# A change to a kernel

A Trainium2 kernel in raw Bass. Each change is traced through the code before it is run; then its result is given, and at the end why.

## The inputs

The reference program's inputs, by name, type and shape:

~~~text
x: float32 [625, 256]
src: int32 [10000]
dst: int32 [10000]
edge_type_16: int32 [10000]
edge_weight: float32 [10000]
edge_weight1: float32 [10000, 1]
node_vec: float32 [625]
L0_gnn_W0: float32 [512, 256]
L0_gnn_b0: float32 [256]
L0_gnn_W1: float32 [512, 256]
L0_gnn_b1: float32 [256]
L0_gnn_W2: float32 [512, 256]
L0_gnn_b2: float32 [256]
L0_gnn_Wf: float32 [1024, 256]
L0_gnn_bf: float32 [256]
L1_gnn_weight: float32 [16, 256, 256]
L1_gnn_gate_weight: float32 [16, 256, 1]
L2_gnn_Wp: float32 [128, 256]
L2_gnn_bp: float32 [128]
L2_gnn_W1: float32 [256, 128]
L2_gnn_b1: float32 [256]
L2_gnn_W2: float32 [256, 128]
L2_gnn_b2: float32 [256]
L3_gnn_gat_w: float32 [256, 256]
L3_gnn_gat_a_src: float32 [4, 64]
L3_gnn_gat_a_tgt: float32 [4, 64]
L3_gnn_gat_b: float32 [256]
L3_gnn_ln_local_g: float32 [256]
L3_gnn_ln_local_b: float32 [256]
L3_gnn_ln_global_g: float32 [256]
L3_gnn_ln_global_b: float32 [256]
L3_gnn_ln2_g: float32 [256]
L3_gnn_ln2_b: float32 [256]
L3_gnn_in_proj_w: float32 [512, 256]
L3_gnn_conv_w: float32 [256, 4]
L3_gnn_conv_b: float32 [256]
L3_gnn_x_proj_w: float32 [48, 256]
L3_gnn_dt_proj_w: float32 [256, 16]
L3_gnn_dt_proj_b: float32 [256]
L3_gnn_A_log: float32 [256, 16]
L3_gnn_D_param: float32 [256]
L3_gnn_out_proj_w: float32 [256, 256]
L3_gnn_wl: float32 [256, 256]
L3_gnn_wg: float32 [256, 256]
L3_gnn_ff1_w: float32 [512, 256]
L3_gnn_ff1_b: float32 [512]
L3_gnn_ff2_w: float32 [256, 512]
L3_gnn_ff2_b: float32 [256]
~~~

## The kernel

This version passes the check below. Parts that the changes do not touch are left out, as marked.

~~~python
from contextlib import ExitStack
import numpy as np
import concourse.bass as bass
from concourse import mybir
ALU = mybir.AluOpType
ACT = mybir.ActivationFunctionType
F32 = mybir.dt.float32
F16 = mybir.dt.float16
BF16 = mybir.dt.bfloat16
I32 = mybir.dt.int32
AX_X = mybir.AxisListType.X
ds = bass.ds
N = 625
T = 125
NT = N // T
E = 10000
ET = E // T
D = 256
C = D // 128
R = 16
Q = 128
NH, FH = 4, 64
NS = 16
RK = 16
DB = RK + 2 * NS
K4 = 4
EPS = 1e-5
BANK = 512
FAR = -1.0e30
PC = {}
# ... lines 31 to 35 left out
PCOLS = at
ROW = {name: i for i, name in enumerate(["bf", "b1", "b2", "a_src", "gat_b", "lnl_g", "lnl_b", "lng_g", "lng_b",
                                         "ln2_g", "ln2_b", "ff2_b"])}
NROW = len(ROW)
WSCALE = 256.0
GT = 4
GROUPS = ET // GT
LOW = NT // 2
UN = 4
RING = 2 * GT
EARLY = 3
X_ROWS = list(range(RK)) * 2 + list(range(RK, DB)) * 3
# ... lines 48 to 54 left out
def pieces(lo, hi):
    out = []
    while lo < hi:
        end = min(hi, (lo // BANK + 1) * BANK)
        out.append((lo, end))
        lo = end
    return out
def gnn_kernel(nc, x_in, edge_int, edge_flt, noise, pcols_in, rows_in, w0_in, w1_in, gw_in, w2_in, w3_in, xw_in, dtw_in,
               out, table):
    ctx = ExitStack()
    with ctx:
        def sb(name, shape, dt=F32):
            return ctx.enter_context(nc.sbuf_tensor(name, shape, dt))
        sems = {}
        def S(name):
            if name not in sems:
                sems[name] = ctx.enter_context(nc.semaphore(name))
            return sems[name]
        ident = sb("ident", [128, 128])
        ones = sb("ones", [128, 1])
        iota = sb("iota", [128, N], F16)
        pcol = sb("pcol", [128, 1])
        ncol = sb("ncol", [128, NT])
# ... lines 78 to 82 left out
        hn = sb("hn", [T, NT, D])
        CT = sb("CT", [T, NT, N])
# ... lines 85 to 100 left out
        half = sb("half", [128, 2])
        atgt = sb("atgt", [128, NH])
        gw_sb = sb("gw_sb", [128, C * R])
        zero = sb("zero", [128, T], F16)
        pick = sb("pick", [128, 2 * NS], BF16)
        span = sb("span", [ET, 2])
        spans = sb("spans", [1, 3, GROUPS])
# ... lines 108 to 110 left out
        PS = ctx.enter_context(nc.psum_tensor("PS", [128, 8 * BANK], F32))
        def a0(lo, n, rows_=128):
            return A0[0:rows_, lo:lo + n]
        def a1(lo, n, rows_=128):
            return A1[0:rows_, lo:lo + n]
        def cut(ap, k):
            return ap.rearrange("p (k n) -> p k n", k=k)
        ohd = A0[0:T, 0:ET * N // 2].bitcast(F16)
        wl0 = [a1(1024 * l, 1024).rearrange("p (k n) -> p k n", k=4) for l in range(3)]
        wf = a1(3072, 2048).rearrange("p (k n) -> p k n", k=8)
        hTs = [cut(a1(5120 + 1250 * l, 1250), C) for l in range(4)]
        g = cut(a1(10120, NT * D, T), NT)
        ohs = A1[0:T, 17025:17025 + RING * N // 2].bitcast(F16).rearrange("p (j n) -> p j n", j=RING)
        tmp = cut(a1(11400, 1250), C)
        idxf = a1(13900, ET, T)
        rcB = a1(12650, N)
        zB = a1(13275, N)
        CTn = cut(a1(13900, NT * N, T), NT)
# ... lines 129 to 135 left out
        GR = 40
        GG = 4
# ... lines 138 to 158 left out
        P = a0(0, 12500, T).rearrange("p (s h n) -> p s h n", s=NT, h=NH)
        V = a0(12500, 5000, T).rearrange("p (j h n) -> p j h n", j=2, h=NH)
# ... lines 161 to 163 left out
        projn = a1(0, NT * NH * 65, T).rearrange("p (s h f) -> p s h f", s=NT, h=NH)
        hl = cut(a1(3378, NT * D, T), NT)
        sa = cut(a1(5938, NT * D, T), NT)
        sb_ = cut(a1(7218, NT * D, T), NT)
        ha = cut(a1(8498, NT * D, T), NT)
        ssrc = small[:, 0:20].rearrange("p (s h) -> p s h", s=NT)
        mx = small[:, 20:25]
        m1 = small[:, 25:26]
        gm = small[:, 26:27]
        den = small[:, 30:50].rearrange("p (s h) -> p s h", s=NT)
        PT = A1[0:T, 7218:7218 + 1563].bitcast(F16)[:, 0:NT * N].rearrange("p (s n) -> p s n", s=NT)
        hn16 = A1[0:T, 8782:8782 + 1280].bitcast(F16).rearrange("p (k s n) -> p k s n", k=2, s=NT)
        xsT = hT
        xcp = cut(a1(18400, 1256), C)
        zT = cut(a0(23125, 1250), C)
        xc = cut(a0(12500, 1250), C)
        dbc = a0(13750, N)
        parts = A0[:, 24632:24632 + 313].bitcast(BF16)[:, 0:N]
        rest = a0(21875, N)
        xw = cut(a0(24375, C * 128), C)
        dt = cut(a0(14375, 1250), C)
        dtx = cut(a0(15625, 1250), C)
        dBx = cut(a0(16875, 1250), 2)
        hs = cut(a0(18125, 1250), 2)
        Cs = cut(a0(19375, 1250), 2)
# ... lines 189 to 201 left out
        def row(name):
            i = ROW[name]
            src = rows_early[:, i:i + 1, :] if i < EARLY else rows_late[:, i - EARLY:i - EARLY + 1, :]
            return src[0:T].to_broadcast([T, NT, D])
        def pc(name, c=0):
            return pcols[:, PC[name] + c:PC[name] + c + 1]
        def W(name, n):
            return w3[:, W3[name]:W3[name] + n]
        def nat(b, s):
            return PS[0:T, b * BANK + s * D:b * BANK + s * D + D]
        def nat_all(b):
            return PS[0:T, b * BANK:b * BANK + NT * D].rearrange("p (s n) -> p s n", s=NT)
        def adjacency(lo, hi):
            return PS[0:T, 128 * lo:128 * hi].rearrange("p (b n) -> p b n", n=128)[:, :, 0:T]
        def squares(flat, lo, hi):
            return flat[:, T * lo:T * hi].rearrange("p (b n) -> p b n", n=T)
        def tr(b, c, rows_=128):
            return PS[0:rows_, (b + 2 * c) * BANK:(b + 2 * c) * BANK + N]
        POOL_TILES, DVE_TILES, P_ORDER = (0, 3), (1, 2, 4), (1, 0, 2, 3, 4)
# ... lines 221 to 238 left out
            def store_rows(r, j):
                sp.wait_ge(S("y_act"), r + 1)
                sp.wait_ge(S("y_dve"), r + 1)
                sp.dma_start(table[ds(r, 1)].rearrange("r (p s) n -> p (r s) n", s=NT),
                             ystage[:, j % 2]).then_inc(S(f"y_stored{j % 2}"), 16)
# ... lines 244 to 263 left out
        def _(pool):
# ... lines 265 to 272 left out
            pool.wait_ge(S("idx_ready"), 1)
            pool.wait_ge(S("table_ready"), 1)
            for t in range(ET):
                if t >= GR:
                    pool.wait_ge(S("lo_ready"), t - GR + 1)
                pool.indirect_dma_start(gath[t % GR], None, table.rearrange("r n f -> (r n) f"),
                                        bass.IndirectOffsetOnAxis(idx[:, t:t + 1], 0)
                                        ).then_inc(S(f"gathered{t % GR // GG}"), 16)
            for s in POOL_TILES:
                pool.wait_ge(S(f"e_exp{s}"), 1)
                pool.tensor_tensor(P[:, s], P[:, s], CT[:, s:s + 1].to_broadcast([T, NH, N]), ALU.mult
                                   ).then_inc(S("p_pool"), 1)
            for n in range(NS):
                for c in range(C):
                    k = C * n + c
                    pool.wait_ge(S("scanned"), k + 1)
                    pool.wait_ge(S("C_ready"), n + 1)
                    if k >= 2:
                        pool.wait_ge(S("y_added"), k - 1)
                    pool.tensor_tensor(hc[:, c], hss[n % 2][:, c], Cs[:, n % 2], ALU.mult).then_inc(S("hc_ready"), 1)
        @block.scalar
        def _(act):
            count = [0]
            def link(ins):
                count[0] += 1
                ins.then_inc(S("act_chain"), 1)
                act.wait_ge(S("act_chain"), count[0])
            def norm_sqrt(k):
                act.wait_ge(S("var_ready"), k)
                act.activation(sd[:, :], ve[:, :], ACT.Sqrt).then_inc(S("std_ready"), 1)
# ... lines 303 to 315 left out
            def relu_transposed(k, dst):
                act.wait_ge(S("tr_done"), k)
                for c in range(C):
                    act.activation(dst[:, c], PS[:, 2 * c * BANK:2 * c * BANK + 640]
                                   .rearrange("p (s n) -> p s n", s=NT)[:, :, 0:T], ACT.Relu
                                   ).then_inc(S("hT_ready"), 1)
# ... lines 322 to 329 left out
            def high_weights(i, j):
                act.wait_ge(S(f"wr_in{j % 4}"), 16 * (i + j // 4 + 1))
                act.activation(w16[j % 4][:, 0], wring[:, j % 4], ACT.Copy, scale=WSCALE
                               ).then_inc(S("whigh_ready"), 1)
            def two_rows(i, j):
                act.wait_ge(S("y_mm"), i * 4 + j + 1)
                if j >= 2 or not isinstance(i, int) or i:
                    act.wait_ge(S(f"y_stored{j % 2}"), 16 * (i * 2 + j // 2))
                for s in range(2):
                    last = act.activation(ystage[:, j % 2, s], nat(3 * (j % 2), s), ACT.Copy,
                                          scale=gate[:, s, ds(i * 4 + j, 1)])
                last.then_inc(S("y_act"), 1)
# ... lines 342 to 390 left out
            def add_source(s):
                if s >= 2:
                    act.wait_ge(S("max_done"), s - 1)
                for h in range(NH):
                    last = act.activation(V[:, s % 2, h], stgt[:, h], ACT.Identity, bias=ssrc[:, s, h:h + 1])
                last.then_inc(S("v_ready"), 1)
# ... lines 397 to 409 left out
            for c in range(C):
                act.wait_ge(S("conv_done"), c + 1)
                act.activation(xc[:, c], xc[:, c], ACT.Silu, bias=pc("conv_b", c)).then_inc(S("xc_ready"), 1)
            act.wait_ge(S("dbc_mm"), 1)
            act.activation(dbc, PS[:, 5 * BANK:5 * BANK + N], ACT.Copy).then_inc(S("dbc_ready"), 1)
            act.activation(parts, PS[:, 5 * BANK:5 * BANK + N], ACT.Copy).then_inc(S("dbc_ready"), 1)
            act.activation(Aneg[:, :, :], pcols[:, PC["A_log"]:PC["A_log"] + C * NS]
                           .rearrange("p (c n) -> p c n", c=C), ACT.Exp).then_inc(S("A_exp"), 1)
            act.wait_ge(S("gm_ready"), 1)
            for s in (0, 1, 3, 2, 4):
                if s == 2:
                    act.wait_ge(S("sp_abs"), 1)
                    act.activation(hs, dBx, ACT.Exp, scale=-1.0).then_inc(S("sp_exp"), 1)
                act.activation(P[:, s], P[:, s], ACT.Exp, bias=gm).then_inc(S(f"e_exp{s}"), 1)
            act.wait_ge(S("sp_w"), 1)
            act.activation(Cs, hc, ACT.Ln).then_inc(S("sp_ln"), 1)
            act.wait_ge(S("attT_mm"), 1)
            act.activation(attT, PS[0:FH + 1, 0:NH * N], ACT.Copy).then_inc(S("attT_ready"), 1)
            act.wait_ge(S("elu_in"), 1)
            act.activation(sb_, sb_, ACT.Exp).then_inc(S("elu_exp"), 1)
            norm_sqrt(5)
            act.wait_ge(S("dt_ready"), 1)
            act.wait_ge(S("A_ready"), 1)
            for n in range(NS):
# ... lines 434 to 440 left out
                if n >= 2:
                    act.wait_ge(S("hc_ready"), C * (n - 1))
                act.activation(Cs[:, n % 2], tr(2, 0), ACT.Copy).then_inc(S("C_ready"), 1)
            act.wait_ge(S("yn_mm"), 1)
            act.activation(yn, nat_all(0), ACT.Copy).then_inc(S("yn_ready"), 1)
            norm_sqrt(6)
            for k, dst in ((5, hlT), (6, haT)):
                act.wait_ge(S("tr_done"), k)
                for c in range(C):
                    act.activation(dst[:, c], PS[:, 2 * c * BANK:2 * c * BANK + 640]
                                   .rearrange("p (s n) -> p s n", s=NT)[:, :, 0:T], ACT.Copy
                                   ).then_inc(S("hT_ready"), 1)
            act.wait_ge(S("g2_mm"), 1)
            act.activation(gt, nat_all(4), ACT.Sigmoid).then_inc(S("gt_ready"), 1)
# ... lines 455 to 464 left out
        def _(pe):
            mm = pe.matmul
            def transposes(src, k):
                for c in range(C):
                    for s in range(NT):
                        last = pe.transpose(PS[:, 2 * c * BANK + 128 * s:2 * c * BANK + 128 * s + T],
                                            src[:, s, 128 * c:128 * c + 128], ident[0:T, 0:T])
                last.then_inc(S("tr_done"), 1)
            def rows_product(bank, lT, r, first):
                for s in range(NT):
                    last = mm(nat(bank, s), lT[:, s * T:s * T + T], r, start=first and s % 2 == 0, stop=False,
                              skip_group_check=True)
                return last
            def wide(out_at, rows_, ops):
                for lo, hi in pieces(out_at, out_at + N):
                    for i, (l, r) in enumerate(ops):
                        last = mm(PS[0:rows_, lo:hi], l, r[:, lo - out_at:hi - out_at],
                                  start=i == 0, stop=i == len(ops) - 1)
                return last
# ... lines 484 to 496 left out
            def for_reached(i, u, add):
                if u == 0:
                    pe.load(reached_regs, reached[0:1, ds(i * UN, UN)])
                reached_reg = reached_regs[(NT + 2) * u:]
                for half_, tiles in enumerate((range(LOW), range(LOW, NT))):
                    with pe.If_ne(reached_reg[NT + half_], 0):
                        for d in tiles:
                            with pe.If_ne(reached_reg[d], 0):
                                add(d)
            def clear(banks, rows_):
                for b in banks:
                    mm(PS[0:T, b * BANK:(b + 1) * BANK], zero[0:T, :], iota[0:T, 0:BANK], start=True, stop=False,
                       skip_group_check=True)
            def close(at_):
                return mm(PS[0:T, at_:at_ + 16], zero[0:T, :], iota[0:T, 0:16], start=False, stop=False,
                          skip_group_check=True)
            def add_edges(i, u, sources):
                def add(d):
                    for j in range(GT):
                        onehot = ohd[:, ds(i * (UN * GT * N) + ((GT * u + j) * N + d * T), T)]
                        for s in range(NT):
                            at_ = d * 128 + s * 640
                            for src_ in sources[j]:
                                mm(PS[0:T, at_:at_ + T], src_[:, s * T:s * T + T], onehot, start=False,
                                   stop=False, skip_group_check=True)
                for_reached(i, u, add)
            pe.wait_ge(S("zero_ready"), 1)
            clear(range(7), T)
            pe.sem_inc(S("ohs_used"), RING)
            with pe.Fori(0, GROUPS // UN) as i:
                for u in range(UN):
                    pe.wait_ge(S("onehots"), 2 * GT * (i * UN + u + 1))
                    add_edges(i, u, [[ohs[:, (GT * u + j) % RING]] for j in range(GT)])
                    close(0).then_inc(S("ohs_used"), GT)
            close(0).then_inc(S("adjacency_done"), 1)
            pe.wait_ge(S("CT_act"), 1)
            pe.wait_ge(S("CT_dve"), 1)
            pe.wait_ge(S("ones_ready"), 1)
            wide(0, 128, [(ones[0:T, :].to_broadcast([T, 128]), CT[:, s]) for s in range(NT)]).then_inc(S("cnt_mm"), 1)
            pe.wait_ge(S("w0_in"), 16)
            pe.wait_ge(S("cnt_used"), 1)
            for l in range(3):
                h, w = hTs[l], wl0[l]
                if l:
                    pe.wait_ge(S("hT_ready"), 2 + C * l)
                for s in range(NT):
                    for c in range(C):
                        last = mm(nat(0, s), h[:, c, s * T:s * T + T], w[:, 2 + c], start=c == 0, stop=c == C - 1)
                last.then_inc(S("g_mm"), 1)
                pe.wait_ge(S("wd_ready"), l + 1)
                pe.wait_ge(S("g_ready"), l + 1)
                pe.wait_ge(S("CTn_ready"), 1)
                for m in range(C):
                    wide((3 + 2 * m) * BANK, 128,
                         [(w[:, c, 128 * m:128 * m + 128], h[:, c]) for c in range(C)] +
                         [(g[:, s, 128 * m:128 * m + 128], CTn[:, s]) for s in range(NT)]
                         ).then_inc(S("pre_mm"), 1)
            pe.wait_ge(S("hT_ready"), 8)
            for s in range(NT):
                for k in range(4 * C):
                    last = mm(nat(0, s), hTs[k // C][:, k % C, s * T:s * T + T], wf[:, k],
                              start=k == 0, stop=k == 4 * C - 1)
            last.then_inc(S("l0_mm_done"), 1)
            pe.wait_ge(S("hn_ready"), 2)
            transposes(hn, 2)
            pe.wait_ge(S("hT_ready"), 10)
            pe.wait_ge(S("params_in"), 64)
            def spread(c, s):
                return hT[:, c].rearrange("p (n s) -> p s n", s=NT)[:, s]
# ... lines 566 to 571 left out
            def relation(i, j, first):
                pe.wait_ge(S("wlow_ready"), i * 4 + j + 1)
                if not first:
                    pe.wait_ge(S("y_act"), i * 4 + j - 1)
                    pe.wait_ge(S("y_dve"), i * 4 + j - 1)
                parts_ = ((0, 0), (0, 1), (1, 0))
                for s in range(NT):
                    for c in range(C):
                        for k, (a, b) in enumerate(parts_):
                            last = mm(nat(3 * (j % 2), s), hT16[:, a, c, s], w16[j][:, b, c],
                                      start=c + k == 0, stop=c + k == C + 1)
                last.then_inc(S("y_mm"), 1)
# ... lines 584 to 587 left out
                    relation(i, j, False)
            pe.wait_ge(S("y_act"), R)
            pe.wait_ge(S("y_dve"), R)
            clear(range(7), T)
            pe.sem_inc(S("wohs_used"), RING)
            with pe.Fori(0, GROUPS // UN) as i:
                for u in range(UN):
                    pe.wait_ge(S("wonehots"), GT * (i * UN + u + 1))
                    add_edges(i, u, [[wohs[(GT * u + j) % RING][:, k] for k in range(2)] for j in range(GT)])
                    close(0).then_inc(S("wohs_used"), GT)
            close(0).then_inc(S("adjacency_done"), 1)
            pe.wait_ge(S("AwT_act"), 1)
            pe.wait_ge(S("AwT_dve"), 1)
            clear(range(3), T)
            pe.sem_inc(S("split_free"), RING)
            with pe.Fori(0, GROUPS // UN) as i:
                for u in range(UN):
                    pe.wait_ge(S("hi_ready"), GT * (i * UN + u + 1))
                    pe.wait_ge(S("lo_ready"), GT * (i * UN + u + 1))
                    def add(d):
                        for j in range(GT):
                            for k in range(2):
                                mm(PS[0:T, d * D:d * D + D],
                                   ohd[:, ds(i * (UN * GT * N) + ((GT * u + j) * N + d * T), T)],
                                   hilo[(GT * u + j) % RING][:, k], start=False, stop=False, skip_group_check=True)
                    for_reached(i, u, add)
                    close(0).then_inc(S("split_free"), GT)
            def along_columns(col):
                for s in range(NT):
                    last = pe.transpose(PS[0:T, 3 * BANK + s * 128:3 * BANK + s * 128 + T],
                                        col[:, s:s + 1].to_broadcast([T, T]), ident[0:T, 0:T])
                last.then_inc(S("keyB_mm"), 1)
# ... lines 620 to 671 left out
            for m in range(2 * C):
                last = wide(2 * m * BANK, 128, [(inw[:, c, 128 * m:128 * m + 128], xsT[:, c]) for c in range(C)])
            last.then_inc(S("in_mm"), 1)
            pe.wait_ge(S("mx_ready"), 1)
            pe.wait_ge(S("xcp_ready"), 2)
            pe.transpose(PS[0:T, 0:T], m1.to_broadcast([T, T]), ident[0:T, 0:T]).then_inc(S("mxT"), 1)
            pe.wait_ge(S("xc_ready"), 2)
            pe.wait_ge(S("zT_ready"), 2)
            pe.wait_ge(S("xw_in"), 16)
            wide(5 * BANK, 128, [(xw[:, c], xc[:, c]) for c in range(C)]).then_inc(S("dbc_mm"), 1)
            pe.wait_ge(S("dbc_ready"), 2)
            for m in range(C):
                last = wide(5 * BANK + N * m, 128, [(dtw[:, 128 * m:128 * m + 128], dbc[0:RK])])
            last.then_inc(S("dt_mm"), 1)
            started = set()
            for k, s in enumerate(P_ORDER):
                if s in POOL_TILES:
                    pe.wait_ge(S("p_pool"), POOL_TILES.index(s) + 1)
# ... lines 690 to 707 left out
            def add_states(n):
                for c in range(C):
                    pe.wait_ge(S("hc_ready"), C * n + c + 1)
                    for lo, hi in pieces(0, N):
                        last = mm(tr(4, c)[:, lo:hi], ident[:, :], hc[:, c, lo:hi],
                                  start=n == 0, stop=n == NS - 1, skip_group_check=True)
                    last.then_inc(S("y_added"), 1)
# ... lines 715 to 766 left out
        def _(dve):
            count = [0]
            def link(ins):
                count[0] += 1
                ins.then_inc(S("dve_chain"), 1)
                dve.wait_ge(S("dve_chain"), count[0])
            def norm(src, dst, k, g=None, b=None, middle=None):
                for s in range(NT):
                    last = dve.bn_stats(st[:, s], src[:, s])
                link(last)
                for s in range(NT):
                    last = dve.bn_aggr(mv[:, s], st[:, s])
                link(last)
                dve.tensor_scalar(ve[:, :], mv[:, :, 1], EPS, None, ALU.add).then_inc(S("var_ready"), 1)
                dve.wait_ge(S("std_ready"), k)
                link(dve.reciprocal(rstd[:, :], sd[:, :]))
                link(dve.tensor_tensor(sd[:, :], rstd[:, :], rstd[:, :], ALU.mult))
                link(dve.tensor_tensor(sd[:, :], sd[:, :], ve[:, :], ALU.mult))
                link(dve.tensor_scalar(sd[:, :], sd[:, :], -0.5, 1.5, ALU.mult, ALU.add))
                link(dve.tensor_tensor(rstd[:, :], rstd[:, :], sd[:, :], ALU.mult))
                for s in range(NT):
                    if g is None:
                        last = dve.tensor_scalar(dst[:, s], src[:, s], mv[:, s, 0:1], rstd[:, s:s + 1],
                                                 ALU.subtract, ALU.mult)
                    else:
                        last = dve.scalar_tensor_tensor(middle[:, s], src[:, s], mv[:, s, 0:1], g[:, s],
                                                        ALU.subtract, ALU.mult)
                if g is not None:
                    link(last)
                    for s in range(NT):
                        last = dve.scalar_tensor_tensor(dst[:, s], middle[:, s], rstd[:, s:s + 1], b[:, s],
                                                        ALU.mult, ALU.add)
                return last
# ... lines 800 to 826 left out
            with dve.Fori(0, ET // RING) as i:
                for j in range(RING):
# ... lines 829 to 832 left out
                    dve.tensor_scalar(ohs[:, j], iota[0:T, :], edgef[:, 0, ds(t, 1)], None, ALU.is_equal
                                      ).then_inc(S("onehots"), 1)
            dve.wait_ge(S("w0_in"), 16)
            for l in range(3):
                dve.tensor_tensor(wl0[l][:, 0:2], wl0[l][:, 0:2], wl0[l][:, 2:4], ALU.subtract
                                  ).then_inc(S("wd_ready"), 1)
            dve.wait_ge(S("adjacency_done"), 1)
            dve.tensor_copy(squares(CTf, 12, 25), adjacency(12, 25)).then_inc(S("CT_dve"), 1)
            dve.wait_ge(S("cnt_mm"), 1)
            link(dve.tensor_scalar(rcB, tr(0, 0), 1.0, None, ALU.max))
            dve.tensor_scalar(zB, tr(0, 0), 1.0, None, ALU.min).then_inc(S("cnt_used"), 1)
            link(dve.reciprocal(rcB, rcB))
            dve.wait_ge(S("CT_dve"), 1)
            dve.tensor_tensor(CTn, CT[:, :, :], A1[0:T, 12650:12650 + N].rearrange("p (s n) -> p s n", s=1)
                              .to_broadcast([T, NT, N]), ALU.mult).then_inc(S("CTn_ready"), 1)
            link(dve.tensor_reduce(deg[:, :], CT[:, :, :], AX_X, ALU.add))
            dve.wait_ge(S("params_in"), 64)
# ... lines 850 to 872 left out
            def low_weights(i, j):
                dve.wait_ge(S("whigh_ready"), i * 4 + j + 1)
                dve.scalar_tensor_tensor(w16[j % 4][:, 1], wring[:, j % 4], WSCALE, w16[j % 4][:, 0],
                                         ALU.mult, ALU.subtract).then_inc(S("wlow_ready"), 1)
            def three_rows(i, j):
                dve.wait_ge(S("y_mm"), i * 4 + j + 1)
                if j >= 2 or not isinstance(i, int) or i:
                    dve.wait_ge(S(f"y_stored{j % 2}"), 16 * (i * 2 + j // 2))
                dve.tensor_tensor(ystage[:, j % 2, 2:5], nat_all(3 * (j % 2))[:, 2:5],
                                  gate[:, 2:5, ds(i * 4 + j, 1)].to_broadcast([T, 3, D]), ALU.mult
                                  ).then_inc(S("y_dve"), 1)
# ... lines 884 to 940 left out
            last.then_inc(S("PT_ready"), 1)
            dve.tensor_scalar(far, CT[:, :, :], 0.0, FAR, ALU.is_equal, ALU.mult).then_inc(S("far_ready"), 1)
            dve.wait_ge(S("rows_late_in"), 16)
            dve.wait_ge(S("projn_ready"), 1)
            sa4 = sa.rearrange("p s (h f) -> p s h f", h=NH)
            asrc = row("a_src").rearrange("p s (h f) -> p s h f", h=NH)
            link(dve.tensor_tensor(sa4, projn[:, :, :, 0:FH], asrc, ALU.mult))
            dve.tensor_reduce(ssrc, sa4, AX_X, ALU.add).then_inc(S("ssrc_ready"), 1)
            dve.memset(xcp[:, :, 0:3], 0.0)
            dve.wait_ge(S("far_ready"), 1)
            for s in range(NT):
                dve.wait_ge(S("v_ready"), s + 1)
                link(dve.scalar_tensor_tensor(P[:, s], V[:, s % 2], 0.2, V[:, s % 2], ALU.mult, ALU.max))
                dve.tensor_tensor_reduce(out=P[:, s], in0=P[:, s],
                                         in1=far[:, s:s + 1].to_broadcast([T, NH, N]), scale=1.0, scalar=-3.0e38,
                                         op0=ALU.add, op1=ALU.max, accum_out=mx[:, s:s + 1]
                                         ).then_inc(S("max_done"), 1)
            dve.wait_ge(S("max_done"), NT)
            dve.tensor_reduce(m1, mx, AX_X, ALU.max).then_inc(S("mx_ready"), 1)
            for c in range(C):
                dve.wait_ge(S("xcp_ready"), c + 1)
                link(dve.tensor_scalar(xc[:, c], xcp[:, c, 0:N], pc("conv_w", K4 * c), None, ALU.mult))
                for k in range(1, K4):
                    last = dve.scalar_tensor_tensor(xc[:, c], xcp[:, c, k:k + N], pc("conv_w", K4 * c + k), xc[:, c],
                                                    ALU.mult, ALU.add)
                    if k < K4 - 1:
                        link(last)
                last.then_inc(S("conv_done"), 1)
                if c == 0:
                    dve.wait_ge(S("mxT"), 1)
                    link(dve.tensor_reduce(gm, PS[0:T, 0:T], AX_X, ALU.max))
                    dve.tensor_scalar(gm, gm, -1.0, None, ALU.mult).then_inc(S("gm_ready"), 1)
            dve.wait_ge(S("A_exp"), 1)
            dve.tensor_scalar(Aneg[:, :, :], Aneg[:, :, :], -1.0, None, ALU.mult).then_inc(S("A_ready"), 1)
            def times_edges(s):
                dve.wait_ge(S(f"e_exp{s}"), 1)
                dve.tensor_tensor(P[:, s], P[:, s], CT[:, s:s + 1].to_broadcast([T, NH, N]), ALU.mult
                                  ).then_inc(S("p_dve"), 1)
            times_edges(DVE_TILES[0])
            dve.wait_ge(S("dt_mm"), 1)
            for c in range(C):
                last = dve.tensor_scalar(dtx[:, c], PS[:, 5 * BANK + N * c:5 * BANK + N * c + N], pc("dt_b", c), None,
                                         ALU.add)
            last.then_inc(S("dt_read"), 1)
            dve.wait_ge(S("dt_read"), 1)
            dve.scalar_tensor_tensor(dBx, dtx, -1.0, dtx, ALU.mult, ALU.max).then_inc(S("sp_abs"), 1)
            link(dve.tensor_scalar(dt, dtx, 0.0, None, ALU.max))
            dve.wait_ge(S("dbc_ready"), 2)
            link(dve.tensor_tensor(rest, dbc, parts, ALU.subtract))
            link(dve.tensor_copy(parts[64:128], rest[64:128]))
# ... lines 991 to 994 left out
            dve.wait_ge(S("sp_exp"), 1)
            dve.tensor_scalar(hc, hs, 1.0, None, ALU.add).then_inc(S("sp_w"), 1)
            dve.wait_ge(S("sp_w"), 1)
            link(dve.scalar_tensor_tensor(dBx, hc, -1.0, hs, ALU.add, ALU.subtract))
# ... lines 999 to 1008 left out
            for s in range(NT):
                last = dve.tensor_tensor(sa4[:, s], att[:, s, :, 0:FH],
                                         den[:, s].rearrange("p (h f) -> p h f", f=1).to_broadcast([T, NH, FH]),
                                         ALU.mult)
            last.then_inc(S("att_used"), 1)
            dve.wait_ge(S("att_used"), 1)
            link(dve.tensor_tensor(sa, sa, hn[:, :, :], ALU.add))
            link(dve.tensor_tensor(sa, sa, row("gat_b"), ALU.add))
            dve.tensor_scalar(sb_, sa, 0.0, None, ALU.min).then_inc(S("elu_in"), 1)
            link(dve.tensor_scalar(sa, sa, 0.0, None, ALU.max))
            dve.wait_ge(S("elu_exp"), 1)
            link(dve.scalar_tensor_tensor(sa, sb_, -1.0, sa, ALU.add, ALU.add))
            norm(sa, hl, 5, row("lnl_g"), row("lnl_b"), hl).then_inc(S("hl_ready"), 1)
            dve.wait_ge(S("dt_ready"), 1)
            def inputs(n, c):
                dve.wait_ge(S("B_mm"), n + 1)
                if n >= 2:
                    dve.wait_ge(S("scanned"), C * (n - 2) + c + 1)
                dve.tensor_tensor(dBxs[n % 2][:, c], dtx[:, c], tr(0, 0), ALU.mult).then_inc(S("B_used"), 1)
            for c in range(C):
                inputs(0, c)
# ... lines 1030 to 1045 left out
            for c in range(C):
                dve.wait_ge(S("y_added"), C * (NS - 1) + c + 1)
                link(dve.scalar_tensor_tensor(xc[:, c], xc[:, c], pc("D", c), tr(4, c), ALU.mult, ALU.add))
                dve.tensor_tensor(xc[:, c], xc[:, c], zT[:, c], ALU.mult).then_inc(S("yT_ready"), 1)
            dve.wait_ge(S("back_mm"), 1)
            dve.tensor_tensor(sa, hn[:, :, :], nat_all(4), ALU.add).then_inc(S("back_used"), 1)
            dve.wait_ge(S("back_used"), 1)
            norm(sa, ha, 6, row("lng_g"), row("lng_b"), ha).then_inc(S("ha_ready"), 1)
            dve.wait_ge(S("ha_ready"), 1)
            link(dve.tensor_tensor(sa, hl, ha, ALU.subtract))
            link(dve.tensor_tensor(x[:, :, :], x[:, :, :], row("ln2_b"), ALU.add))
            dve.wait_ge(S("gt_ready"), 1)
            link(dve.tensor_tensor(sa, sa, gt, ALU.mult))
            dve.tensor_tensor(hf, sa, ha, ALU.add).then_inc(S("hf_ready"), 1)
            dve.wait_ge(S("hf_ready"), 1)
            link(dve.tensor_tensor(sa, hf, row("ff2_b"), ALU.add))
# ... lines 1062 to 1064 left out
def kernel(x, src, dst, edge_type_16, edge_weight, edge_weight1, node_vec, L1_gnn_weight, L1_gnn_gate_weight, **w):
# ... lines 1066 to 1068 left out
    def edges(a):
        return np.asarray(a).reshape(ET, T).T
    def chunks(a):
        a = np.asarray(a)
        return a.reshape(-1, 128, a.shape[1]).transpose(1, 0, 2).reshape(128, -1)
    def vec(name):
        return f[name].reshape(-1, 128).T
# ... lines 1076 to 1099 left out
    args = [nc.dram_tensor("in_" + name, a.shape, mybir.dt.from_np(a.dtype), kind="ExternalInput").ap()
            for name, a in arrays.items()]
    out = nc.dram_tensor("out_x", (N, D), F32, kind="ExternalOutput").ap()
    table = nc.dram_tensor("table", (R, N, D), F32, kind="Internal").ap()
# ... lines 1104 to 1106 left out
~~~

## The check

Each version is built for the chip and then run in the instruction-level simulator with its race detector on. The run must end, and the outputs must be finite and agree with the reference within bounds. A version can fail by a data race, a semaphore race, a deadlock, NaN or inf, wrong values, a read of memory that it has not written, or a refusal by the build. The simulator fills memory that was never written with NaN and refuses most reads of bytes that still belong to an earlier tile.

## Change 1, to the kernel above

~~~diff
--- before.py
+++ after.py
@@ -71,7 +71,7 @@
                 sems[name] = ctx.enter_context(nc.semaphore(name))
             return sems[name]
         ident = sb("ident", [128, 128])
-        ones = sb("ones", [128, 1])
+        ones = sb("ones", [128, 1], F16)
         iota = sb("iota", [128, N], F16)
         pcol = sb("pcol", [128, 1])
         ncol = sb("ncol", [128, NT])
@@ -101,7 +101,7 @@
         half = sb("half", [128, 2])
         atgt = sb("atgt", [128, NH])
         gw_sb = sb("gw_sb", [128, C * R])
-        zero = sb("zero", [128, T], F16)
+        zero = sb("zero", [128, 128], F16)
         pick = sb("pick", [128, 2 * NS], BF16)
         span = sb("span", [ET, 2])
         spans = sb("spans", [1, 3, GROUPS])
@@ -164,7 +164,7 @@
         projn = a1(0, NT * NH * 65, T).rearrange("p (s h f) -> p s h f", s=NT, h=NH)
         hl = cut(a1(3378, NT * D, T), NT)
         sa = cut(a1(5938, NT * D, T), NT)
-        sb_ = cut(a1(7218, NT * D, T), NT)
+        sb_ = hl
         ha = cut(a1(8498, NT * D, T), NT)
         ssrc = small[:, 0:20].rearrange("p (s h) -> p s h", s=NT)
         mx = small[:, 20:25]
@@ -176,13 +176,13 @@
         xsT = hT
         xcp = cut(a1(18400, 1256), C)
         zT = cut(a0(23125, 1250), C)
-        xc = cut(a0(12500, 1250), C)
-        dbc = a0(13750, N)
+        xc = cut(a1(7218, 1250), C)
+        dbc = a1(8498, N)
         parts = A0[:, 24632:24632 + 313].bitcast(BF16)[:, 0:N]
         rest = a0(21875, N)
         xw = cut(a0(24375, C * 128), C)
         dt = cut(a0(14375, 1250), C)
-        dtx = cut(a0(15625, 1250), C)
+        dtx = cut(a1(3378, 1250), C)
         dBx = cut(a0(16875, 1250), 2)
         hs = cut(a0(18125, 1250), 2)
         Cs = cut(a0(19375, 1250), 2)
@@ -282,6 +282,11 @@
                 pool.wait_ge(S(f"e_exp{s}"), 1)
                 pool.tensor_tensor(P[:, s], P[:, s], CT[:, s:s + 1].to_broadcast([T, NH, N]), ALU.mult
                                    ).then_inc(S("p_pool"), 1)
+            pool.wait_ge(S("att_used"), 1)
+            pool.tensor_tensor(sa, sa, hn[:, :, :], ALU.add).then_inc(S("sa_sum"), 1)
+            pool.wait_ge(S("rows_late_in"), 16)
+            pool.wait_ge(S("sa_sum"), 1)
+            pool.tensor_tensor(sa, sa, row("gat_b"), ALU.add).then_inc(S("sa_sum"), 1)
             for n in range(NS):
                 for c in range(C):
                     k = C * n + c
@@ -417,7 +422,7 @@
                            .rearrange("p (c n) -> p c n", c=C), ACT.Exp).then_inc(S("A_exp"), 1)
             act.wait_ge(S("gm_ready"), 1)
             for s in (0, 1, 3, 2, 4):
-                if s == 2:
+                if s == 1:
                     act.wait_ge(S("sp_abs"), 1)
                     act.activation(hs, dBx, ACT.Exp, scale=-1.0).then_inc(S("sp_exp"), 1)
                 act.activation(P[:, s], P[:, s], ACT.Exp, bias=gm).then_inc(S(f"e_exp{s}"), 1)
@@ -425,9 +430,6 @@
             act.activation(Cs, hc, ACT.Ln).then_inc(S("sp_ln"), 1)
             act.wait_ge(S("attT_mm"), 1)
             act.activation(attT, PS[0:FH + 1, 0:NH * N], ACT.Copy).then_inc(S("attT_ready"), 1)
-            act.wait_ge(S("elu_in"), 1)
-            act.activation(sb_, sb_, ACT.Exp).then_inc(S("elu_exp"), 1)
-            norm_sqrt(5)
             act.wait_ge(S("dt_ready"), 1)
             act.wait_ge(S("A_ready"), 1)
             for n in range(NS):
@@ -441,8 +443,11 @@
                 if n >= 2:
                     act.wait_ge(S("hc_ready"), C * (n - 1))
                 act.activation(Cs[:, n % 2], tr(2, 0), ACT.Copy).then_inc(S("C_ready"), 1)
+            act.wait_ge(S("elu_in"), 1)
+            act.activation(sb_, sb_, ACT.Exp).then_inc(S("elu_exp"), 1)
             act.wait_ge(S("yn_mm"), 1)
             act.activation(yn, nat_all(0), ACT.Copy).then_inc(S("yn_ready"), 1)
+            norm_sqrt(5)
             norm_sqrt(6)
             for k, dst in ((5, hlT), (6, haT)):
                 act.wait_ge(S("tr_done"), k)
@@ -503,14 +508,14 @@
                         for d in tiles:
                             with pe.If_ne(reached_reg[d], 0):
                                 add(d)
-            def clear(banks, rows_):
+            def clear(banks):
                 for b in banks:
-                    mm(PS[0:T, b * BANK:(b + 1) * BANK], zero[0:T, :], iota[0:T, 0:BANK], start=True, stop=False,
+                    mm(PS[:, b * BANK:(b + 1) * BANK], zero[0:T, :], iota[0:T, 0:BANK], start=True, stop=False,
                        skip_group_check=True)
             def close(at_):
-                return mm(PS[0:T, at_:at_ + 16], zero[0:T, :], iota[0:T, 0:16], start=False, stop=False,
+                return mm(PS[:, at_:at_ + 16], zero[0:T, :], iota[0:T, 0:16], start=False, stop=False,
                           skip_group_check=True)
-            def add_edges(i, u, sources):
+            def add_edges(i, u, sources, counted=False):
                 def add(d):
                     for j in range(GT):
                         onehot = ohd[:, ds(i * (UN * GT * N) + ((GT * u + j) * N + d * T), T)]
@@ -519,43 +524,53 @@
                             for src_ in sources[j]:
                                 mm(PS[0:T, at_:at_ + T], src_[:, s * T:s * T + T], onehot, start=False,
                                    stop=False, skip_group_check=True)
+                        if counted:
+                            mm(PS[:, (NT * NT + d) * 128:(NT * NT + d) * 128 + T], ones[0:T, :].to_broadcast([T, 128]), onehot,
+                               start=False, stop=False, skip_group_check=True)
                 for_reached(i, u, add)
             pe.wait_ge(S("zero_ready"), 1)
-            clear(range(7), T)
+            pe.wait_ge(S("ones_ready"), 1)
+            clear(range(8))
             pe.sem_inc(S("ohs_used"), RING)
             with pe.Fori(0, GROUPS // UN) as i:
                 for u in range(UN):
                     pe.wait_ge(S("onehots"), 2 * GT * (i * UN + u + 1))
-                    add_edges(i, u, [[ohs[:, (GT * u + j) % RING]] for j in range(GT)])
+                    add_edges(i, u, [[ohs[:, (GT * u + j) % RING]] for j in range(GT)], True)
                     close(0).then_inc(S("ohs_used"), GT)
             close(0).then_inc(S("adjacency_done"), 1)
+            pe.wait_ge(S("w0_in"), 16)
             pe.wait_ge(S("CT_act"), 1)
-            pe.wait_ge(S("CT_dve"), 1)
-            pe.wait_ge(S("ones_ready"), 1)
-            wide(0, 128, [(ones[0:T, :].to_broadcast([T, 128]), CT[:, s]) for s in range(NT)]).then_inc(S("cnt_mm"), 1)
-            pe.wait_ge(S("w0_in"), 16)
-            pe.wait_ge(S("cnt_used"), 1)
             for l in range(3):
                 h, w = hTs[l], wl0[l]
-                if l:
-                    pe.wait_ge(S("hT_ready"), 2 + C * l)
-                for s in range(NT):
-                    for c in range(C):
-                        last = mm(nat(0, s), h[:, c, s * T:s * T + T], w[:, 2 + c], start=c == 0, stop=c == C - 1)
+                for c in range(C):
+                    if l:
+                        pe.wait_ge(S("hT_ready"), C * l + c + 1)
+                    last = rows_product(0, h[:, c], w[:, 2 + c], c == 0)
                 last.then_inc(S("g_mm"), 1)
                 pe.wait_ge(S("wd_ready"), l + 1)
+                if l == 0:
+                    pe.wait_ge(S("CT_dve"), 1)
+                    pe.wait_ge(S("cnt_used"), 1)
+                def sums(m, ops, first):
+                    at_ = (3 + 2 * m) * BANK
+                    for lo, hi in pieces(at_, at_ + N):
+                        for i, (l_, r) in enumerate(ops):
+                            last = mm(PS[:, lo:hi], l_, r[:, lo - at_:hi - at_], start=first and i == 0, stop=False,
+                                      skip_group_check=True)
+                    return last
+                for m in range(C):
+                    sums(m, [(w[:, c, 128 * m:128 * m + 128], h[:, c]) for c in range(C)], True)
                 pe.wait_ge(S("g_ready"), l + 1)
                 pe.wait_ge(S("CTn_ready"), 1)
                 for m in range(C):
-                    wide((3 + 2 * m) * BANK, 128,
-                         [(w[:, c, 128 * m:128 * m + 128], h[:, c]) for c in range(C)] +
-                         [(g[:, s, 128 * m:128 * m + 128], CTn[:, s]) for s in range(NT)]
+                    sums(m, [(g[:, s, 128 * m:128 * m + 128], CTn[:, s]) for s in range(NT)], False
                          ).then_inc(S("pre_mm"), 1)
-            pe.wait_ge(S("hT_ready"), 8)
-            for s in range(NT):
-                for k in range(4 * C):
-                    last = mm(nat(0, s), hTs[k // C][:, k % C, s * T:s * T + T], wf[:, k],
-                              start=k == 0, stop=k == 4 * C - 1)
+            for k in range(4 * C):
+                if k == 3 * C:
+                    pe.wait_ge(S("hT_ready"), 7)
+                if k == 3 * C + 1:
+                    pe.wait_ge(S("hT_ready"), 8)
+                last = rows_product(0, hTs[k // C][:, k % C], wf[:, k], k == 0)
             last.then_inc(S("l0_mm_done"), 1)
             pe.wait_ge(S("hn_ready"), 2)
             transposes(hn, 2)
@@ -588,7 +603,7 @@
                     relation(i, j, False)
             pe.wait_ge(S("y_act"), R)
             pe.wait_ge(S("y_dve"), R)
-            clear(range(7), T)
+            clear(range(7))
             pe.sem_inc(S("wohs_used"), RING)
             with pe.Fori(0, GROUPS // UN) as i:
                 for u in range(UN):
@@ -598,7 +613,7 @@
             close(0).then_inc(S("adjacency_done"), 1)
             pe.wait_ge(S("AwT_act"), 1)
             pe.wait_ge(S("AwT_dve"), 1)
-            clear(range(3), T)
+            clear(range(3))
             pe.sem_inc(S("split_free"), RING)
             with pe.Fori(0, GROUPS // UN) as i:
                 for u in range(UN):
@@ -672,9 +687,6 @@
             for m in range(2 * C):
                 last = wide(2 * m * BANK, 128, [(inw[:, c, 128 * m:128 * m + 128], xsT[:, c]) for c in range(C)])
             last.then_inc(S("in_mm"), 1)
-            pe.wait_ge(S("mx_ready"), 1)
-            pe.wait_ge(S("xcp_ready"), 2)
-            pe.transpose(PS[0:T, 0:T], m1.to_broadcast([T, T]), ident[0:T, 0:T]).then_inc(S("mxT"), 1)
             pe.wait_ge(S("xc_ready"), 2)
             pe.wait_ge(S("zT_ready"), 2)
             pe.wait_ge(S("xw_in"), 16)
@@ -683,6 +695,8 @@
             for m in range(C):
                 last = wide(5 * BANK + N * m, 128, [(dtw[:, 128 * m:128 * m + 128], dbc[0:RK])])
             last.then_inc(S("dt_mm"), 1)
+            pe.wait_ge(S("mx_ready"), 1)
+            pe.transpose(PS[0:T, 0:T], m1.to_broadcast([T, T]), ident[0:T, 0:T]).then_inc(S("mxT"), 1)
             started = set()
             for k, s in enumerate(P_ORDER):
                 if s in POOL_TILES:
@@ -838,9 +852,9 @@
                                   ).then_inc(S("wd_ready"), 1)
             dve.wait_ge(S("adjacency_done"), 1)
             dve.tensor_copy(squares(CTf, 12, 25), adjacency(12, 25)).then_inc(S("CT_dve"), 1)
-            dve.wait_ge(S("cnt_mm"), 1)
-            link(dve.tensor_scalar(rcB, tr(0, 0), 1.0, None, ALU.max))
-            dve.tensor_scalar(zB, tr(0, 0), 1.0, None, ALU.min).then_inc(S("cnt_used"), 1)
+            cnt = PS[:, NT * NT * 128:(NT * NT + NT) * 128].rearrange("p (d n) -> p d n", d=NT)[:, :, 0:T]
+            link(dve.tensor_scalar(cut(rcB, NT), cnt, 1.0, None, ALU.max))
+            dve.tensor_scalar(cut(zB, NT), cnt, 1.0, None, ALU.min).then_inc(S("cnt_used"), 1)
             link(dve.reciprocal(rcB, rcB))
             dve.wait_ge(S("CT_dve"), 1)
             dve.tensor_tensor(CTn, CT[:, :, :], A1[0:T, 12650:12650 + N].rearrange("p (s n) -> p s n", s=1)
@@ -947,8 +961,20 @@
             link(dve.tensor_tensor(sa4, projn[:, :, :, 0:FH], asrc, ALU.mult))
             dve.tensor_reduce(ssrc, sa4, AX_X, ALU.add).then_inc(S("ssrc_ready"), 1)
             dve.memset(xcp[:, :, 0:3], 0.0)
+            def convolve():
+                for c in range(C):
+                    dve.wait_ge(S("xcp_ready"), c + 1)
+                    link(dve.tensor_scalar(xc[:, c], xcp[:, c, 0:N], pc("conv_w", K4 * c), None, ALU.mult))
+                    for k in range(1, K4):
+                        last = dve.scalar_tensor_tensor(xc[:, c], xcp[:, c, k:k + N], pc("conv_w", K4 * c + k),
+                                                        xc[:, c], ALU.mult, ALU.add)
+                        if k < K4 - 1:
+                            link(last)
+                    last.then_inc(S("conv_done"), 1)
             dve.wait_ge(S("far_ready"), 1)
             for s in range(NT):
+                if s == 3:
+                    convolve()
                 dve.wait_ge(S("v_ready"), s + 1)
                 link(dve.scalar_tensor_tensor(P[:, s], V[:, s % 2], 0.2, V[:, s % 2], ALU.mult, ALU.max))
                 dve.tensor_tensor_reduce(out=P[:, s], in0=P[:, s],
@@ -957,34 +983,24 @@
                                          ).then_inc(S("max_done"), 1)
             dve.wait_ge(S("max_done"), NT)
             dve.tensor_reduce(m1, mx, AX_X, ALU.max).then_inc(S("mx_ready"), 1)
-            for c in range(C):
-                dve.wait_ge(S("xcp_ready"), c + 1)
-                link(dve.tensor_scalar(xc[:, c], xcp[:, c, 0:N], pc("conv_w", K4 * c), None, ALU.mult))
-                for k in range(1, K4):
-                    last = dve.scalar_tensor_tensor(xc[:, c], xcp[:, c, k:k + N], pc("conv_w", K4 * c + k), xc[:, c],
-                                                    ALU.mult, ALU.add)
-                    if k < K4 - 1:
-                        link(last)
-                last.then_inc(S("conv_done"), 1)
-                if c == 0:
-                    dve.wait_ge(S("mxT"), 1)
-                    link(dve.tensor_reduce(gm, PS[0:T, 0:T], AX_X, ALU.max))
-                    dve.tensor_scalar(gm, gm, -1.0, None, ALU.mult).then_inc(S("gm_ready"), 1)
+            dve.wait_ge(S("dt_mm"), 1)
+            for c in range(C):
+                last = dve.tensor_scalar(dtx[:, c], PS[:, 5 * BANK + N * c:5 * BANK + N * c + N], pc("dt_b", c), None,
+                                         ALU.add)
+            last.then_inc(S("dt_read"), 1)
+            dve.wait_ge(S("mxT"), 1)
+            link(dve.tensor_reduce(gm, PS[0:T, 0:T], AX_X, ALU.max))
+            dve.tensor_scalar(gm, gm, -1.0, None, ALU.mult).then_inc(S("gm_ready"), 1)
             dve.wait_ge(S("A_exp"), 1)
             dve.tensor_scalar(Aneg[:, :, :], Aneg[:, :, :], -1.0, None, ALU.mult).then_inc(S("A_ready"), 1)
+            dve.wait_ge(S("dt_read"), 1)
+            dve.scalar_tensor_tensor(dBx, dtx, -1.0, dtx, ALU.mult, ALU.max).then_inc(S("sp_abs"), 1)
+            link(dve.tensor_scalar(dt, dtx, 0.0, None, ALU.max))
             def times_edges(s):
                 dve.wait_ge(S(f"e_exp{s}"), 1)
                 dve.tensor_tensor(P[:, s], P[:, s], CT[:, s:s + 1].to_broadcast([T, NH, N]), ALU.mult
                                   ).then_inc(S("p_dve"), 1)
             times_edges(DVE_TILES[0])
-            dve.wait_ge(S("dt_mm"), 1)
-            for c in range(C):
-                last = dve.tensor_scalar(dtx[:, c], PS[:, 5 * BANK + N * c:5 * BANK + N * c + N], pc("dt_b", c), None,
-                                         ALU.add)
-            last.then_inc(S("dt_read"), 1)
-            dve.wait_ge(S("dt_read"), 1)
-            dve.scalar_tensor_tensor(dBx, dtx, -1.0, dtx, ALU.mult, ALU.max).then_inc(S("sp_abs"), 1)
-            link(dve.tensor_scalar(dt, dtx, 0.0, None, ALU.max))
             dve.wait_ge(S("dbc_ready"), 2)
             link(dve.tensor_tensor(rest, dbc, parts, ALU.subtract))
             link(dve.tensor_copy(parts[64:128], rest[64:128]))
@@ -1011,14 +1027,6 @@
                                          den[:, s].rearrange("p (h f) -> p h f", f=1).to_broadcast([T, NH, FH]),
                                          ALU.mult)
             last.then_inc(S("att_used"), 1)
-            dve.wait_ge(S("att_used"), 1)
-            link(dve.tensor_tensor(sa, sa, hn[:, :, :], ALU.add))
-            link(dve.tensor_tensor(sa, sa, row("gat_b"), ALU.add))
-            dve.tensor_scalar(sb_, sa, 0.0, None, ALU.min).then_inc(S("elu_in"), 1)
-            link(dve.tensor_scalar(sa, sa, 0.0, None, ALU.max))
-            dve.wait_ge(S("elu_exp"), 1)
-            link(dve.scalar_tensor_tensor(sa, sb_, -1.0, sa, ALU.add, ALU.add))
-            norm(sa, hl, 5, row("lnl_g"), row("lnl_b"), hl).then_inc(S("hl_ready"), 1)
             dve.wait_ge(S("dt_ready"), 1)
             def inputs(n, c):
                 dve.wait_ge(S("B_mm"), n + 1)
@@ -1047,6 +1055,12 @@
                 dve.wait_ge(S("y_added"), C * (NS - 1) + c + 1)
                 link(dve.scalar_tensor_tensor(xc[:, c], xc[:, c], pc("D", c), tr(4, c), ALU.mult, ALU.add))
                 dve.tensor_tensor(xc[:, c], xc[:, c], zT[:, c], ALU.mult).then_inc(S("yT_ready"), 1)
+            dve.wait_ge(S("sa_sum"), 2)
+            dve.tensor_scalar(sb_, sa, 0.0, None, ALU.min).then_inc(S("elu_in"), 1)
+            link(dve.tensor_scalar(sa, sa, 0.0, None, ALU.max))
+            dve.wait_ge(S("elu_exp"), 1)
+            link(dve.scalar_tensor_tensor(sa, sb_, -1.0, sa, ALU.add, ALU.add))
+            norm(sa, hl, 5, row("lnl_g"), row("lnl_b"), hl).then_inc(S("hl_ready"), 1)
             dve.wait_ge(S("back_mm"), 1)
             dve.tensor_tensor(sa, hn[:, :, :], nat_all(4), ALU.add).then_inc(S("back_used"), 1)
             dve.wait_ge(S("back_used"), 1)
~~~

### Trace

1. Hunks in order.
- `ones` becomes F16; `zero` grows to 128 columns.
- `sb_` becomes an alias of `hl`, A1 3378..4658.
- `xc` moves to A1 7218..8468, `dbc` to A1 8498..9123, `dtx` to A1 3378..4628.
- GpSimd gains two adds on `sa`, with semaphore `sa_sum`.
- ScalarE issues `hs` exp before tile 1, and moves the ELU exp and `norm_sqrt(5)` past the scan.
- `clear` and `close` write 128 partitions; `clear(range(8))` adds bank 7.
- `add_edges` accumulates counts at column (25+d)*128; `cnt_mm` goes.
- The layer loop uses `rows_product` and a split `sums`; `hT_ready` waits become finer.
- `mxT` moves behind `dt_mm`.
- VectorE reads counts directly, runs `convolve` at s == 3, writes `dtx` before `gm`, and runs ELU plus norm 5 after the scan.

2. Are the count matmuls legal and in bounds? For d = 0, 1, 2 they start at 3200, 3328, 3456, in bank 6 (3072..3583); d = 3, 4 start at 3584, 3712, in bank 7. Each is 125 wide and crosses no bank. Both operands are F16 with 125 contraction rows, and the output has 128 rows. Adjacency block 24 ends at 3197, so columns are disjoint in bank 6. `clear(range(8))` starts both banks, and later writes use `start=False`, so nothing clears another group's bits. `zero[0:T, :]` gives 128 output rows, matching `PS[:, ...]`. The memsets of `zero` and `ones` are left out; the waits `zero_ready` and `ones_ready` stand before first use.

3. Is the count the same number? Each edge contributes one to its destination column, once per j and not once per s. Formerly ones times CT summed over all sources gave that same total. Unreached tiles remain zero from the clear. Values are exact in FP32 accumulation.

4. Who orders the count read? VectorE waits `adjacency_done`, incremented on the last `close(0)` after all PE matmuls. The Trainium skill's TensorE page states that matmuls complete in program order, so that increment covers the counts. `cut(rcB, NT)` is [128,5,125], as is `cnt`. The max is linked before the reciprocal, and `cnt_used` follows the second read.

5. Does the PE touch banks VectorE still reads? After `CT_act`, `rows_product(0, ...)` writes columns 0..1279, banks 0 to 2. VectorE reads blocks 12 to 24, columns 1536..3199, then counts in banks 6 and 7. No common bank. `sums` for m = 0 covers 1536..2160 (banks 3, 4), m = 1 covers 2560..3184 (banks 5, 6), and both follow `CT_dve` and `cnt_used` at l = 0. ScalarE's share, blocks 0 to 11, is left out but matches the other range.

6. Does `rows_product` accumulate correctly? For c = 0, starts occur at s = 0, 2, 4, the first writers of banks 0, 1, 2. s = 1 and 3 find cleared bits and overwrite. The PSUM page of the Trainium skill describes this: first flag only on the bank's first matmul, later groups in disjoint columns. For c = 1 all add. The final product starts only at k = 0 of eight. The two `sums` calls start each bank piece once, in separate banks per m, so the held partial sum survives until the second call.

7. Finer `hT_ready`: l = 1 waits 3 then 4; l = 2 waits 5 then 6; the final product waits 7 at k = 6 and 8 at k = 7. The former totals were 4, 6, 8. Could the odd counts be met by the wrong half? Not if the compute instructions of one engine increment in c order. The visible `relu_transposed` increments from ScalarE in c order; the layers' producer is left out. Before banks 3 to 6 restart, both halves of the previous layer have been awaited. Banks 0 to 2 are free by `g_ready`. `wd_ready` precedes any use of `w[:, c]`.

8. Convolution inside the maximum loop: can it deadlock? ScalarE's `add_source(4)` waits `max_done` 3, met after s = 0, 1, 2, before `convolve`. `xcp_ready` follows `in_mm`, which has no dependency on the maximum in the printed lines. After it, `conv_done` lets Silu run while VectorE finishes s = 3 and 4. The ScalarE block order is partly left out, but either order of `xcp` and the sources is satisfiable.

9. Do the new addresses collide? V is A0 12500..17500, still read at s = 3, 4; `xc` and `dbc` have left it, which closes the evident hazard. `xc` overlaps PT (7218..8781) and `dbc` overlaps PT's tail and `hn16`; the PE finishes those reads before `in_mm`, assuming they build `xsT`, whose lines are left out. `sa` ends at 7218, exactly where `xc` begins. `ha` begins at 8498, past `xc`, and is written after `back_mm`. Homes of `hss`, `dBxs`, `attT` and `yn` are left out; `sa` is newly live across the scan, so this cannot be fully closed.

10. The moved `mxT`: it lost `xcp_ready`, but `xc_ready` 2 follows `conv_done` 2, hence `xcp_ready` 2, so bank 0 has been read. The dt product spans 2560..3809, banks 5 to 7, after `dbc_ready` 2 and `zT_ready` 2. VectorE runs `mx_ready`, `dt_mm`, `mxT`, `gm_ready`; the PE runs `dt_mm` then `mxT`. No cycle. ScalarE after exp of tile 0 waits `sp_abs`, which VectorE issues before `times_edges(1)`. It closes. `dt`, `dBx` and `hs` are written with V no longer needed, after `max_done` 5.

11. GpSimd additions: operands `sa`, `hn` and `rows_late` are SBUF, so the engine may read them. The first waits `att_used`; the second waits `sa_sum` 1 and `rows_late_in`; VectorE waits `sa_sum` 2. One engine increments it. Pool reaches `hc` afterwards, and VectorE sets `att_used` before scanning, so no cycle.

12. Late ELU: `sb_` overwrites `dtx` after the last `y_added`, so all `inputs` reads are done. Exp waits `elu_in`; VectorE waits `elu_exp`; the linked add finishes reading `sb_` before norm 5 writes `hl`. ScalarE then waits `yn_mm`, enabled by `yT_ready`, which precedes `elu_in`. `norm_sqrt(5)` follows and needs `var_ready` 5, already coming. Could the PE wait `hl_ready` before `yn_mm`? Its transposes use banks 0 to 3, and ScalarE reads them only after `norm_sqrt(6)`, which needs `back_mm`; placing them before yn would already have clashed. After `yn_ready`, the wait is met before VectorE waits `back_mm`.

13. Norm 5 and norm 6 now adjoin. The overwrite of `sa` comes after norm 5's linked reads; `back_used` separates later `st`, `mv` and `rstd` writes. `ve` is rewritten after `std_ready` 5.

14. Weighing: no printed line yields a certain fault. The riskiest new access is the count read in banks 6 and 7, closed by `adjacency_done` before it and `cnt_used` before `sums`. The residual risk is hidden buffer overlap with `sa`, `xc` or `dtx`, which would appear as a race or wrong values. The forecast is a pass.

Verdict before the run: it passes the check (chance of passing: 73 in 100).

### Result

The version failed with a data race.

~~~text
RaceCondition: Single-core race (core 0)
READ(CT) without proper synchronization with prior op WRITE(CT) which is Activation instruction #4, but this READ is only synchronized with Activation instructions through #3.
Prior Instruction I-598 : ACT Activation wait:S[adjacency_done]>=1 out=[dt.float32@CT_set:[[3125, 125], [1, 1500]]] in=[dt.float32@PS_set:[[4096, 125], [128, 12], [1, 125]], 0, 1, 0] func=ActivationFunctionType.Copy  update:S[CT_act]++1
Current Instruction I-6225 : DVE TensorTensor wait:S[CT_dve]>=1 out=[dt.float32@A1_set+13900:[[19656, 125], [1, 3125]]] in=[dt.float32@CT_set:[[3125, 125], [1, 3125]], dt.float32@A1_set+12650:[[19656, 125], [0, 5], [1, 625]]] op=AluOpType.mult  update:S[CTn_ready]++1
~~~

## Trying a fix

The message says that the VectorE multiply writing `CTn` reads all 3125 columns of `CT`, while columns 0 to 1499 come from ScalarE instruction #4, which increments `CT_act`; VectorE is ordered only through ScalarE #3. The read waits `CT_dve`, which covers VectorE's own blocks 12 to 24. Before the change, the PE waited `CT_act` and `CT_dve`, then issued the count product with `cnt_mm`, and VectorE waited `cnt_mm`. Deleting `dve.wait_ge(S("cnt_mm"), 1)` cut that chain. `adjacency_done` precedes the ScalarE copy, so it cannot replace it. A repair must put the ScalarE copy that increments `CT_act` before the read. A wait beside `CT_dve` does so, leaves the direct count reads free of it, and also covers the later `deg` reduction of `CT`. The PE still waits `CT_act` itself.

~~~diff
--- before.py
+++ after.py
@@ -858,4 +858,5 @@
             link(dve.reciprocal(rcB, rcB))
             dve.wait_ge(S("CT_dve"), 1)
+            dve.wait_ge(S("CT_act"), 1)
             dve.tensor_tensor(CTn, CT[:, :, :], A1[0:T, 12650:12650 + N].rearrange("p (s n) -> p s n", s=1)
                               .to_broadcast([T, NT, N]), ALU.mult).then_inc(S("CTn_ready"), 1)
~~~

`CT_act` reaches 1 when the named ScalarE copy completes, so both the `CTn` multiply and the `deg` reduction follow all of `CT`. The copy needs only `adjacency_done`, so the wait adds no cycle, and it changes no count. The remaining risk is a later fault that this early race hid: the moved homes of `xc`, `dbc` and `dtx`, or `sa` kept alive across the scan, against buffers whose lines are left out. A pass is more likely than not. Chance of passing: 71 in 100.

The patched version passed the check.

The run confirms that the missing order on `CT_act` was the fault and that no second fault lay behind it in the check; the patched version was not run on a chip. The patch cures the race and keeps the whole change. It gives up the overlap of the `CTn` multiply with ScalarE's copy, which was the race. "The copy needs only `adjacency_done`" fits its printed wait, but ScalarE's earlier lines are left out.

## Why change 1 failed

The rule that decides the case is in the message, and the Trainium skill's big-picture page agrees: engines synchronize only through semaphores, and unsynced access to the same memory is a real hazard. Before the change the PE's passage through `CT_act` and then `cnt_mm` protected the read. A chip could read stale CT (not run).

The trace in hindsight. Step 4 is where the check stopped short. It follows the deleted wait only to the count reads: "VectorE waits `adjacency_done`, incremented on the last `close(0)`". That is right for the counts in PSUM, but it assumes that the `cnt_mm` wait protected nothing else. Step 1 had noted "`cnt_mm` goes"; no step listed what that wait carried, though the diff shows the kept `pe.wait_ge(S("CT_act"), 1)` just before the removed product.

Step 5 set ScalarE's share at blocks 0 to 11, but used that only for PSUM banks and never asked about the SBUF destination. Step 14's "no printed line yields a certain fault" is therefore false, and it ranked the count read as riskiest when the CT read after it was open. Its forecast of a pass, with only hidden buffer overlap as the residual risk, is false for the same reason.

To carry over. When a change removes a wait on a semaphore, list the producing engine's own work and every wait it had passed before incrementing it, and check that each later read or write on the waiting engine, or on an engine ordered through it, that touches the same bytes, or in PSUM the same bank and quadrant, still has an order with that work and with what those waits covered.
